# A change to a kernel

A Trainium2 kernel in raw Bass. Each change is traced through the code before it is run; then its result is given, and at the end why.

## The inputs

The reference program's inputs, by name, type and shape:

~~~text
x: float32 [8, 100, 512]
ctx_1024: float32 [8, 722, 512]
mask_BxS2_bk0: bool [8, 722]
L0_ffn_gate: float32 [512, 16]
L0_ffn_W1: float32 [16, 512, 1024]
L0_ffn_b1: float32 [16, 1024]
L0_ffn_W2: float32 [16, 1024, 512]
L0_ffn_b2: float32 [16, 512]
L1_xattn_ln_x_g: float32 [512]
L1_xattn_ln_x_b: float32 [512]
L1_xattn_ln_l_g: float32 [512]
L1_xattn_ln_l_b: float32 [512]
L1_xattn_q_gamma: float32 [64]
L1_xattn_k_gamma: float32 [64]
L1_xattn_W_q: float32 [512, 512]
L1_xattn_W_kv: float32 [512, 1024]
L1_xattn_W_out: float32 [512, 512]
L1_xattn_b_out: float32 [512]
L1_ffn_Wg: float32 [4, 512]
L1_ffn_bg: float32 [4]
L1_ffn_Wi: float32 [2048, 512]
L1_ffn_Wo: float32 [512, 2048]
L1_ffn_A: float32 [4, 4, 512]
L1_ffn_B: float32 [4, 2048, 4]
~~~

## The kernel

This version passes the check below. Parts that the changes do not touch are left out, as marked.

~~~python
import numpy as np
import concourse.bass as bass
from concourse import mybir
from contextlib import ExitStack
FP32 = mybir.dt.float32
BF16 = mybir.dt.bfloat16
FP16 = mybir.dt.float16
I32 = mybir.dt.int32
U32 = mybir.dt.uint32
ALU = mybir.AluOpType
ACT = mybir.ActivationFunctionType
AX = mybir.AxisListType.X
B, S, D = 8, 100, 512
C = 722
P = 128
KD = D // P
# ... lines 17 to 32 left out
XT = B * S
Q = P // 2
DQ = D // 2
# ... lines 36 to 43 left out
def allocator(nc, ctx):
# ... lines 45 to 49 left out
    def sb(name, shape, dt=FP32):
        return ctx.enter_context(nc.sbuf_tensor(name, shape, dt))
    def pb(name, shape):
# ... lines 53 to 55 left out
        bank = ctx.enter_context(nc.psum_tensor(name, [P, 512], FP32))[0:shape[0], 0:n]
        return bank if len(shape) == 2 else bank.rearrange("p (a b) -> p a b", b=shape[2])
    def sem(name):
        used.append(nc.alloc_semaphore(name))
        return used[-1]
# ... lines 61 to 67 left out
def keep_awake(pe, bank, square, n):
    for i in range(n):
        pe.matmul(bank[:, 0:P], square[:, :], square[:, :], start=True, stop=True)
def distances(nc, io, res):
    ctx = ExitStack()
    with ctx:
        sb, pb, sem = allocator(nc, ctx)
        x_sb, ident = res["x"], res["ident"]
        ones = res["ones"]
        xl = res["Wmem"][0:S, 0:B * D].rearrange("p (b d) -> p b d", d=D)
# ... lines 78 to 82 left out
        lens = res["Wmem"][0:S, B * D:B * D + B * S].rearrange("p (b s) -> p b s", s=S)
# ... lines 84 to 144 left out
        def _(sp):
            for g in range(B // 2):
                sp.dma_start(x_sb[:, 2 * g:2 * g + 2, :], io["x"][2 * g:2 * g + 2].rearrange("b s d -> s b d")).then_inc(x_in[g], 16)
# ... lines 148 to 196 left out
        def _(dve):
            link = make_linker(dve, res["dve_chain"])
            dve.memset(d2[:, :, :, :], 0.0).then_inc(zf, 1)
            for g in range(B // 2):
                bs = slice(2 * g, 2 * g + 2)
                dve.wait_ge(x_in[g], 16)
                layernorm_stats(link, dve, x_sb[:, bs, :], stats[:, bs, :], mv[:, bs, :], 2)
# ... lines 204 to 206 left out
                for b in (2 * g, 2 * g + 1):
                    dve.tensor_scalar(xl[:, b, :], x_sb[:, b, :], mv[:, b, 0:1], rstd[:, b:b + 1],
# ... lines 209 to 234 left out
            link(dve.scalar_tensor_tensor(length[:, :], mv[:, :, 1], float(D), length[:, :], ALU.mult, ALU.mult))
# ... lines 236 to 346 left out
def warp(nc, io, res):
    ctx = ExitStack()
    with ctx:
        sb, pb, sem = allocator(nc, ctx)
        ctx_rows, fill, ident = res["ctx_rows"], res["fill"], res["ident"]
# ... lines 352 to 371 left out
        gap_whole, blend_whole = [pb(f"gap{j}", [P, D]) for j in range(2)], [pb(f"blend{j}", [P, D]) for j in range(2)]
# ... lines 373 to 375 left out
        pidx_bank, pfil_bank = [pb(f"pidx{i}", [P, D]) for i in range(2)], [pb(f"pfil{i}", [P, D]) for i in range(2)]
        pidx, pfil = [bank[:, 0:2] for bank in pidx_bank], [bank[:, 0:KC] for bank in pfil_bank]
        whole = res["Wmem"]
        kept = whole[:, 0:B * D].rearrange("p (b d) -> p b d", d=D)
# ... lines 380 to 484 left out
        def read_index(act, b):
            act.wait_ge(idx_mm, b + 1)
            act.copy(idxf[:, b:b + 1], pidx[b % 2][:, 0:1])
            act.copy(t128[:, b:b + 1], pidx[b % 2][:, 1:2])
            act.copy(fill[:, b, :], pfil[b % 2][0:S, :]).then_inc(idx_rd, 1)
# ... lines 490 to 515 left out
        def scales(pool):
            pool.wait_ge(summed, B)
            pool.tensor_scalar(mean[:, :], total[:, :], -1.0 / D, None, ALU.mult).then_inc(mean_ok, 1)
            pool.wait_ge(squared0, B)
            pool.tensor_scalar(square[:, :], square[:, :], 1.0 / D, EPS, ALU.mult, ALU.add).then_inc(var_ok, 1)
# ... lines 521 to 542 left out
        def products(pe, n, parts):
# ... lines 544 to 551 left out
            for i in parts:
                bank, c, k = (kbank, vbank)[i // KD][u], i // KD * D, i % KD
                ins = pe.matmul(bank[:, :], lnT[u][:, k, :], Wkv[:, k, c:c + D], start=k == 0, stop=k == KD - 1)
            if parts[-1] == 2 * KD - 1:
                ins.then_inc(kv_mm, 1)
        def keep_keys(act, n):
# ... lines 558 to 560 left out
            act.copy(keys[n % 2], kbank[n % 2][:, :]).then_inc(k_ok, 1)
        def keep_values(act, n):
            if n >= 2:
                act.wait_ge(v_out[n % 2], 16 * (n // 2))
            act.copy(vals[n % 2], vbank[n % 2][:, :]).then_inc(v_ok, 1)
# ... lines 566 to 607 left out
        def keep_keys_T(act, n):
# ... lines 609 to 611 left out
            act.copy(keysT[n % 2], turned_n[:, :]).then_inc(keyT_ok, 1)
# ... lines 613 to 640 left out
        def keep_path(act, i):
            q0, q1 = copies[i]
            act.wait_ge(scanned_r, ST - q0)
            act.copy(path[:, :, q0:q1].rearrange("p a s -> p s a"), walk[:, q0:q1, NC - 2:0:-2]).then_inc(path_ok, 1)
# ... lines 645 to 790 left out
        ins = dve.bn_stats(stats[:, i, :], src[:, i, :])
    link(ins)
    for i in range(n):
        ins = dve.bn_aggr(mv[:, i, :], stats[:, i, :])
# ... lines 795 to 806 left out
def route(nc, io, res):
    ctx = ExitStack()
    with ctx:
        sb, pb, sem = allocator(nc, ctx)
        x_sb, ctx_rows, ident, ones = res["x"], res["ctx_rows"], res["ident"], res["ones"]
        NPF = 2
        pathb = res["pathb"]
        pathf = res["cost_mem"][:, B * D:B * D + NPF * CT * S].rearrange("p (t s) -> p t s", s=S)
        gate_w = sb("gate_w", [P, KD, E_N])
        xn = res["cost_mem"][0:S, 0:B * D].rearrange("p (b d) -> p b d", d=D)
# ... lines 817 to 827 left out
        before, all_rows = sb("before", [S, S], BF16), sb("all_rows", [S, S], BF16)
# ... lines 829 to 849 left out
        px_whole = [pb(f"px{i}", [P, D]) for i in range(2)]
# ... lines 851 to 863 left out
        def _(sp):
# ... lines 865 to 873 left out
            for b in range(B):
                sp.wait_ge(xn_ok, b + 1)
                sp.dma_start(res["sum_d"][b * S:(b + 1) * S, :], x_sb[:, b, :]).then_inc(kept_rows, 16)
# ... lines 877 to 879 left out
        def _(pool):
# ... lines 881 to 902 left out
            for i, to in enumerate((res["xg_sb"][:, 0, 0:DQ], res["xg_sb"][:, 1, 0:DQ], res["xg_sb"][:, 0, DQ:D])):
# ... lines 904 to 964 left out
        def _(act):
# ... lines 966 to 987 left out
            act.copy(kept_same, same)
            act.wait_ge(in_ok, TOPK)
            act.copy(kept_tile, in_tile)
        @block.vector
        def _(dve):
# ... lines 993 to 1020 left out
            for b in range(B):
# ... lines 1022 to 1025 left out
                dve.tensor_tensor(x_sb[:, b, :], x_sb[:, b, :], px[b % 2][:, :], ALU.add).then_inc(x_ok, 1)
# ... lines 1027 to 1029 left out
                link(dve.bn_stats(stats[:, b, :], x_sb[:, b, :]))
# ... lines 1031 to 1034 left out
                dve.tensor_scalar(xn[:, b, :], x_sb[:, b, :], mv[:, b, 0:1], rstd[:, b:b + 1], ALU.subtract, ALU.mult).then_inc(xn_ok, 1)
# ... lines 1036 to 1088 left out
def expert_parts(io, res, sb, sem, bank):
    x_sb, ident = res["x"], res["ident"]
    W1 = [res["W_first"], res["shared"][:, 0:KD * H].rearrange("p (k h) -> p k h", h=H)]
    W2 = [res["W_second"], res["shared"][:, KD * H:2 * KD * H].rearrange("p (j d) -> p j d", d=D)]
    HH, JH = H // 2, HJ // 2
# ... lines 1094 to 1097 left out
    raw, y_last, y_more = pieces[:, 2, 0:DQ], pieces[:, 2, DQ:D], pieces[:, 3, 0:DQ]
    b2 = [pieces[:, 4, u * DQ:(u + 1) * DQ] for u in range(2)]
    xT = pieces[:, 5, 0:KD * Q].rearrange("p (k s) -> p k s", s=Q)
    first_rows, rows, ahead = xg[:, 0, 0:DQ], xg[:, 1, 0:DQ], xg[:, 0, DQ:D]
    from_row, to_more, to_last = (sb(n, [P, 1], I32) for n in ("from_row", "to_more", "to_last"))
    pa = [bank[0][:, 0:DQ], bank[1][:, 0:DQ]]
    pt, px, py = bank[2:4], bank[4][:, 0:DQ], bank[5][:, 0:DQ]
    turned = [(i, n, half, (2 * i + n) + JH * half) for i in range(2) for n in range(2) for half in range(2)]
# ... lines 1106 to 1114 left out
    pgate = bank[6][:, 0:3 * CHUNKS]
# ... lines 1116 to 1125 left out
    def expert_sp(sp):
# ... lines 1127 to 1140 left out
        sp.dma_start(res["bout"][:, :], io["bout"].rearrange("(o d) -> o d", o=1).broadcast_to([S, D])).then_inc(res["vec_in"], 16)
# ... lines 1142 to 1157 left out
        for b in range(B):
            sp.dma_start(x_sb[:, b, :], res["sum_d"][b * S:(b + 1) * S, :]).then_inc(x_back[b], 16)
    def expert_pe(pe):
# ... lines 1161 to 1179 left out
        def second_layer(c, w):
            pe.wait_ge(py_rd, c)
            for i, n, half, j in turned:
# ... lines 1183 to 1237 left out
    def expert_act(act):
        def keep_rows(c):
            act.wait_ge(xt_mm, c + 2)
            act.wait_ge(a_mm[1], c + 1)
            act.copy(xT.rearrange("p (h m) s -> p m h s", h=2), px.rearrange("p (m h s) -> p m h s", m=2, h=2)).then_inc(xt_ok, 1)
        def pass_on(c):
            act.wait_ge(xg_in[2], 16 * c + 16)
            act.copy(rows, ahead).then_inc(rows_ok, 1)
            act.copy(from_row[:, :], res["gidx"][:, bass.ds(c + 3, 1)]).then_inc(from_ok, 1)
        act.wait_ge(xt_mm, 1)
        act.copy(xT.rearrange("p (h m) s -> p m h s", h=2), px.rearrange("p (m h s) -> p m h s", m=2, h=2)).then_inc(xt_ok, 1)
        act.wait_ge(a_mm[0], 1)
        act.copy(pre[:, 0:DQ], pa[0]).then_inc(a_rd[0], 1)
# ... lines 1251 to 1253 left out
        with act.Fori(0, E_N - 1, 2) as e:
            for u in range(2):
                c0, c1 = chunks_of(act, e + u)
                with act.Fori(c0 + 1, c1 + 1) as c:
                    act.wait_ge(t_mm, 2 * c - 1)
                    for i, n, half, j in turned[0:JH]:
# ... lines 1260 to 1263 left out
                    act.copy(pre[:, 0:DQ], pa[0]).then_inc(a_rd[0], 1)
                    keep_rows(c)
                    pass_on(c)
    def expert_dve(dve):
        def keep_second(c):
            dve.wait_ge(a_mm[1], c + 1)
            dve.tensor_copy(pre[:, DQ:D], pa[1]).then_inc(a_rd[1], 1)
        def hidden(c, e):
            dve.wait_ge(t_mm, 2 * c)
            for i, n, half, j in turned[JH:]:
# ... lines 1274 to 1339 left out
def attend(nc, io, res):
    ctx = ExitStack()
    with ctx:
        sb, pb, sem = allocator(nc, ctx)
        x_sb, ident, lat, att = res["x"], res["ident"], res["lat"], res["att"]
# ... lines 1345 to 1362 left out
        vc = part(B * D).rearrange("p (b d) -> p b d", d=D)
# ... lines 1364 to 1368 left out
        bank = [pb(f"ba{i}", [P, D]) for i in range(8)]
        turn_b, val_b, qk_b, sum_b = bank[0:2], bank[2:4], bank[4:7], bank[7]
        bs = [bank[4 + i][0:S, 0:NK] for i in range(4)]
        bp = [bank[i][:, 0:4 * S].rearrange("p (t s) -> p t s", s=S) for i in range(2)]
        bo = bank[2:4]
# ... lines 1374 to 1386 left out
        last_out, expert_sp, expert_pe, expert_act, expert_pool, expert_dve = expert_parts(io, res, sb, sem, bank)
        full_sp, full_pe, full_act, full_pool, full_dve = full_batches(io, res, sb, sem, bank, qT[:, :, :].rearrange("p k n -> p (k n)"))
# ... lines 1389 to 1414 left out
        def _(pool):
# ... lines 1416 to 1435 left out
            for b in range(B):
                pool.wait_ge(lat_ok, b + 1)
                pool.tensor_tensor(x_sb[:, b, :], x_sb[:, b, :], bout[:, :], ALU.add).then_inc(xb_ok, 1)
# ... lines 1439 to 1444 left out
        def _(pe):
# ... lines 1446 to 1452 left out
            def value_rows(b):
# ... lines 1454 to 1458 left out
                for k in range(KD):
                    ins = pe.matmul(val_b[b % 2][0:S, :], lnT[:, k, b * S:(b + 1) * S], Wkv[:, k, D:2 * D], start=k == 0, stop=k == KD - 1)
# ... lines 1461 to 1533 left out
            def turn_x(b, i):
# ... lines 1535 to 1537 left out
                for k in range(KD):
                    ins = pe.transpose(bank[i][:, k * P:k * P + S], xn[:, b % 2, k * P:(k + 1) * P], ident[0:S, 0:S])
                ins.then_inc(x_mm, 1)
            def logits(b, i):
# ... lines 1542 to 1546 left out
                for k in range(KD):
                    ins = pe.matmul(bank[i][0:S, 0:E_L + ER], xT[:, k, b * S:(b + 1) * S], res["WgA"][:, k, :], start=k == 0, stop=k == KD - 1)
                ins.then_inc(l_mm, 1)
            def low_T():
# ... lines 1551 to 1553 left out
                for b in range(HB):
                    ins = pe.transpose(bank[0][:, b * S:(b + 1) * S], res["low"][:, b, :], ident[0:S, 0:S])
                ins.then_inc(lt_mm, 1)
            def spread_weights(k):
# ... lines 1558 to 1563 left out
                pe.matmul(bank[1 - k][:, 0:NH2], res["ones"][0:S, :], res["wdiag"][k].rearrange("p b s -> p (b s)"), start=True, stop=True).then_inc(wb_mm, 1)
# ... lines 1565 to 1620 left out
        def _(act):
# ... lines 1622 to 1661 left out
            def keep_x(b, i):
                act.wait_ge(x_mm, b + 1)
                act.wait_ge(v_mm, B)
                act.activation(xT[:, :, b * S:(b + 1) * S], bank[i][:, :].rearrange("p (k s) -> p k s", k=KD)[:, :, 0:S],
# ... lines 1666 to 1695 left out
            for p in range(PAIRS + PB):
# ... lines 1697 to 1701 left out
                if p == TAIL + 1:
                    act.wait_ge(lt_mm, 1)
                    act.activation(lowT[:, 0:NH2], bank[0][:, 0:NH2], ACT.Copy).then_inc(lt_ok, 1)
                if p == TAIL + 2:
                    act.wait_ge(wb_mm, 2)
                    act.activation(wb[1][:, 0:NH2], bank[0][:, 0:NH2], ACT.Copy).then_inc(wb_ok[1], 1)
# ... lines 1708 to 1717 left out
        def _(dve):
            link = make_linker(dve, res["dve_chain"])
            def variances(m):
                for b in (2 * m, 2 * m + 1):
                    dve.wait_ge(x_back[b], 16)
                    ins = dve.bn_stats(stats[:, b, :], x_sb[:, b, :])
# ... lines 1724 to 1728 left out
            def normalise(m):
                dve.wait_ge(root_ok, m + 1)
                link(dve.reciprocal(rstd[:, 2 * m:2 * m + 2], rstd[:, 2 * m:2 * m + 2]))
                for b in (2 * m, 2 * m + 1):
                    dve.tensor_scalar(lat[:, b, :], x_sb[:, b, :], mv[:, b, 0:1], rstd[:, b:b + 1], ALU.subtract, ALU.mult).then_inc(lat_ok, 1)
# ... lines 1734 to 1776 left out
            def add_x(b):
                dve.wait_ge(w_mm, b + 1)
                dve.wait_ge(xb_ok, b + 1)
                dve.scalar_tensor_tensor(x_sb[:, b, :], bo[b % 2][0:S, :], few[0:S, b:b + 1], x_sb[:, b, :], ALU.mult, ALU.add).then_inc(out_ok, 1)
            def moments(b):
                dve.wait_ge(out_ok, b + 1)
                link(dve.bn_stats(res["stats_f"][:, b, :], x_sb[:, b, :]))
                dve.bn_aggr(res["mv_f"][:, b, :], res["stats_f"][:, b, :]).then_inc(mv_ok, 1)
            def norm_x(b):
# ... lines 1786 to 1789 left out
                dve.tensor_scalar(xn[:, b % 2, :], x_sb[:, b, :], res["mv_f"][:, b, 0:1], res["rs"][:, b:b + 1], ALU.subtract, ALU.mult).then_inc(xn_ok, 1)
            def keep_logits(b, i):
# ... lines 1792 to 1794 left out
                dve.tensor_tensor(res["lga"][:, b, :], bank[i][0:S, 0:E_L + ER], res["bgx"], ALU.add).then_inc(lg_ok, 1)
            for i in range(4):
                lowest(i)
            for p in range(PAIRS + PB):
# ... lines 1799 to 1827 left out
                if p == TAIL + 1:
                    dve.wait_ge(wb_mm, 1)
                    dve.tensor_copy(wb[0][:, 0:NH2], bank[1][:, 0:NH2]).then_inc(wb_ok[0], 1)
            keep_logits(NORMED - 1, 0)
def full_batches(io, res, sb, sem, bank, spare_cols):
# ... lines 1833 to 1837 left out
    ident, x_sb = res["ident"], res["x"]
# ... lines 1839 to 1849 left out
    q, o = part(D)[0:S, :], part(D)[0:S, :]
# ... lines 1851 to 1857 left out
    bt, b0, b1, p0, p1, bo = bank[0:6]
# ... lines 1859 to 1880 left out
    def full_pe(pe):
        def body(b, r):
# ... lines 1883 to 1890 left out
            def turned(dst, src, rr):
# ... lines 1892 to 1902 left out
            for t in range(NT):
                turn(turned(bt, rows[0:KR[t], t, :], KR[t]))
            for t in range(NT):
                for w in (Wkv[:, :, 0:D], Wkv[:, :, D:2 * D]):
                    turn(times(b0[0:KR[t], :], lambda k: lnT[:, k, cols[t]:cols[t] + KR[t]], w))
            turn(times(b0[0:S, :], lambda k: lnT[:, k, C:NKD], Wq))
            for t in range(NT):
                turn(turned(bt, rows[0:KR[t], t, :], KR[t]))
            turn(turned(bt, q[:, :], S))
# ... lines 1912 to 1928 left out
            turn(turned(bt, o[:, :], S))
# ... lines 1930 to 1953 left out
    def full_dve(dve):
# ... lines 1955 to 1959 left out
        def body(b, r):
# ... lines 1961 to 1975 left out
            dve.tensor_copy(rows[0:S, CT, :], x_sb[:, bass.ds(b, 1), :].rearrange("p o d -> p (o d)"))
# ... lines 1977 to 2003 left out
            def unit(x, rr):
                xh = x.rearrange("p (h d) -> p h d", d=DH)
                dve.tensor_tensor(sc[0:S, 0:D] if rr == S else prT[0:rr, 0:6, :].rearrange("p t s -> p (t s)")[:, 0:D], x, x, ALU.mult)
                sq = (sc[0:S, 0:D] if rr == S else prT[0:rr, 0:6, :].rearrange("p t s -> p (t s)")[:, 0:D]).rearrange("p (h d) -> p h d", d=DH)
# ... lines 2008 to 2034 left out
            for h in range(HEADS):
                take()
                for i, bank in enumerate((b0, b1)):
                    dve.tensor_tensor_reduce(out=sc[:, i * HALF:(i + 1) * HALF], in0=bank[0:S, 0:HALF], in1=bias[:, i * HALF:(i + 1) * HALF],
# ... lines 2039 to 2060 left out
            dve.tensor_tensor(x_sb[:, bass.ds(b, 1), :].rearrange("p o d -> p (o d)"), x_sb[:, bass.ds(b, 1), :].rearrange("p o d -> p (o d)"), b0[0:S, :], ALU.add)
# ... lines 2062 to 2066 left out
F, E_L, R_L = 2048, 4, 4
FJ = F // P
# ... lines 2069 to 2081 left out
    res["topi"] = part(B * 8)[0:S, :].bitcast(U32).rearrange("p (b c) -> p b c", b=B)
    res["topf"] = part(B * 8)[0:S, :].rearrange("p (b c) -> p b c", b=B)
    res["hot"] = [part(B * E_L)[0:S, :].rearrange("p (b e) -> p b e", b=B) for k in range(2)]
    res["lmax"], res["lsum"], res["rs"] = (part(B)[0:S, :] for i in range(3))
    res["iota_f"], res["bgx"], res["minus_half"] = part(E_L)[0:S, :], part(E_L + ER)[0:S, :], part(1)[0:S, :]
    res["mv_f"] = part(B * 2)[0:S, :].rearrange("p (b c) -> p b c", b=B)
    res["stats_f"] = part(B * 6)[0:S, :].rearrange("p (b c) -> p b c", b=B)
    res["WgA"] = part(KD * (E_L + ER)).rearrange("p (k c) -> p k c", k=KD)
    res["xn_f"] = res["tiles"][0:S, 0:2, :]
    res["Wi"] = [res["Wmem"][:, k * F:(k + 1) * F] for k in range(KD - 1)] + [res["tiles"][:, 4:8, :].rearrange("p t d -> p (t d)")]
class head_parts:
    def __init__(self, res):
        self.res = res
        self.sub_ok, self.exp_ok = res["head_sub"], res["head_exp"]
    def rows(self, name, g):
        return self.res[name][:, g * B // 2:(g + 1) * B // 2]
    def wide(self, name, g):
        return self.rows(name, g).unsqueeze(2).broadcast_to([S, B // 2, E_L])
    def largest(self, dve, link, g):
        score, lga = self.rows("score", g)[:, :, 0:E_L], self.rows("lga", g)[:, :, 0:E_L]
        link(dve.tensor_reduce(self.rows("lmax", g), lga, AX, ALU.max))
        dve.tensor_tensor(score, lga, self.wide("lmax", g), ALU.subtract).then_inc(self.sub_ok, 1)
    def exp(self, act, g):
        score = self.rows("score", g)[:, :, 0:E_L]
        act.wait_ge(self.sub_ok, g + 1)
        act.activation(score, score, ACT.Exp).then_inc(self.exp_ok, 1)
    def shares(self, dve, link, g):
        score = self.rows("score", g)[:, :, 0:E_L]
        dve.wait_ge(self.exp_ok, g + 1)
        link(dve.tensor_reduce(self.rows("lsum", g), score, AX, ALU.add))
        link(dve.reciprocal(self.rows("lsum", g), self.rows("lsum", g)))
        link(dve.tensor_tensor(score, score, self.wide("lsum", g), ALU.mult))
    def two_best(self, dve, link, g):
        score, top, topi = (self.rows(n, g) for n in ("score", "top", "topi"))
        for b in range(B // 2):
            ins = dve.max(top[:, b, :], score[:, b, :])
        link(ins)
        for b in range(B // 2):
            ins = dve.max_index(topi[:, b, :], top[:, b, :], score[:, b, :])
        link(ins)
    def one_hot(self, dve, link, g):
        topf, hot = self.rows("topf", g), [h[:, g * B // 2:(g + 1) * B // 2, :] for h in self.res["hot"]]
        link(dve.tensor_copy(topf, self.rows("topi", g)))
        for k in range(2):
            ins = dve.tensor_tensor(hot[k], self.res["iota_f"].unsqueeze(1).broadcast_to([S, B // 2, E_L]),
                                    topf[:, :, k:k + 1].broadcast_to([S, B // 2, E_L]), ALU.is_equal)
        link(ins)
        link(dve.tensor_tensor(hot[1], hot[1], hot[0], ALU.subtract))
    def low_rank(self, dve, g):
        for b in range(g * B // 2, (g + 1) * B // 2):
            for k in range(2):
                ins = dve.tensor_tensor(self.res["low"][:, b, :].rearrange("p (u k c) -> p u k c", u=2, k=2)[:, :, k, 0:ER].rearrange("p u (e r) -> p u e r", r=R_L),
                                        self.res["lga"][:, b, E_L:E_L + ER].rearrange("p (e r) -> p e r", r=R_L).unsqueeze(1).broadcast_to([S, 2, E_L, R_L]),
                                        self.res["hot"][k][:, b, :].unsqueeze(1).unsqueeze(3).broadcast_to([S, 2, E_L, R_L]), ALU.mult)
        return ins
    def weight_diag(self, dve, ident, g, k):
        return dve.tensor_tensor(self.res["wdiag"][k], ident[0:S, 0:S].unsqueeze(1).broadcast_to([S, B // 2, S]),
                                 self.rows("top", g)[:, :, k:k + 1].broadcast_to([S, B // 2, S]), ALU.mult)
def feed_forward(nc, io, res):
    ctx = ExitStack()
    with ctx:
        sb, pb, sem = allocator(nc, ctx)
        x_sb, ident, ones = res["x"], res["ident"], res["ones"]
        Wi, xn, xT, lowT, wb = res["Wi"], res["xn_f"], res["xT"], res["lowT"], res["wb"]
        tiles = res["tiles"]
        WoT, Bt = tiles[:, 8:8 + FJ, :], tiles[:, 8 + FJ:12 + FJ, :].rearrange("p t d -> p (t d)")
        NT4 = XT // 2
        room = tiles[:, 12 + FJ:SLOT_TILES + 2, :].rearrange("p t d -> p (t d)")
        h1, h2, hs = ([room[:, i * NT4:(i + 1) * NT4] for i in r] for r in (range(4), range(4, 6), range(6, 10)))
        outT = [sb(f"outT{k}", [P, NT4]) for k in range(KD)]
        LAST = B - 1
        head = head_parts(res)
        NBK, NPAIR = 4, FJ
        BACK_AT = FJ // 2 + 2
        bank = [pb(f"bf{i}", [P, 512]) for i in range(NBK)]
        acc = [pb(f"acc{i}", [P, 512]) for i in range(4)]
        turned = [bank[2 * (BACK_AT + b - 1) % NBK] for b in range(B // 2)] + bank
        w_in, wo_in = sem("wf_in"), [sem(f"wo_in{c}") for c in range(4)]
        (mv_ok, rs_step, rs_ok, xn_ok, t_mm, t_ok, l_mm, low_ok, lt_mm, lt_ok, rep_ok, wb_mm, wb_ok,
         base_mm, read1, d_mm, read2, hs_ok, acc_mm, acc_rd, out_s) = (sem("f_" + n) for n in (
# ... lines 2162 to 2167 stand in the diff
            for i in range(4):
# ... lines 2169 to 2178 stand in the diff
            pool.wait_ge(mv_ok, 1)
            pool.tensor_scalar(rs, res["mv_f"][:, LAST, 1:2], EPS, None, ALU.add).then_inc(rs_step, 1)
            pool.wait_ge(rs_step, 1)
            pool.tensor_tensor(rs, rs, res["minus_half"][:, 0:1], ALU.pow).then_inc(rs_ok, 1)
            for i in range(2 * FJ):
                pool.wait_ge(read2, i + 1)
                if i >= 4:
                    pool.wait_ge(acc_mm, i - 3)
                pool.tensor_tensor(hs[i % 4][:, :], h1[i % 4][:, :], h2[i % 2][:, :], ALU.add).then_inc(hs_ok, 1)
        @block.scalar
        def _(act):
            act.wait_ge(t_mm, 1)
            act.activation(xT[:, :, LAST * S:B * S], acc[0][:, :].rearrange("p (k s) -> p k s", k=KD)[:, :, 0:S], ACT.Copy).then_inc(t_ok, 1)
            head.exp(act, 1)
            act.wait_ge(lt_mm, 1)
            act.activation(lowT[:, NT4:XT], acc[2][:, 0:NT4], ACT.Copy).then_inc(lt_ok, 1)
# ... lines 2195 to 2206 stand in the diff
                pe.wait_ge(xn_ok, 1)
                for k in range(KD):
                    ins = pe.transpose(acc[0][:, k * P:k * P + S], xn[:, LAST % 2, k * P:(k + 1) * P], ident[0:S, 0:S])
                ins.then_inc(t_mm, 1)
            def logits_last():
                pe.wait_ge(t_ok, 1)
                for k in range(KD):
                    ins = pe.matmul(acc[1][0:S, 0:E_L + ER], xT[:, k, LAST * S:B * S], res["WgA"][:, k, :], start=k == 0, stop=k == KD - 1)
                ins.then_inc(l_mm, 1)
            def low_T():
                pe.wait_ge(low_ok, 1)
                for b in range(B // 2, B):
                    ins = pe.transpose(acc[2][:, (b % 4) * S:(b % 4 + 1) * S], res["low"][:, b, :], ident[0:S, 0:S])
                ins.then_inc(lt_mm, 1)
            def spread_weights(k):
                pe.wait_ge(rep_ok, k + 1)
                pe.matmul(acc[3 * (1 - k)][:, 0:NT4], ones[0:S, :], res["wdiag"][k].rearrange("p b s -> p (b s)"), start=True, stop=True).then_inc(wb_mm, 1)
            def base_x(i):
                g, f = i // FJ, i % FJ
                if i == 0:
                    pe.wait_ge(res["wi_in"], 16 * KD)
                if i >= NBK:
                    pe.wait_ge(read2, i - NBK + 1)
                for k in range(KD):
                    pe.matmul(bank[i % NBK][:, 0:NT4], Wi[k][:, f * P:(f + 1) * P], xT[:, k, g * NT4:(g + 1) * NT4], start=k == 0, stop=False)
                if i == 0:
                    turn_last()
                if i == 1:
                    logits_last()
                if i == 4:
                    low_T()
                if i == 5:
                    spread_weights(0)
                    spread_weights(1)
            def base(i):
                g, f = i // FJ, i % FJ
                r = 64 * (i % 2)
                if i == 0:
                    pe.wait_ge(w_in, 64)
                if i == FJ:
                    pe.wait_ge(lt_ok, 1)
                pe.matmul(bank[i % NBK][:, 0:NT4], Bt[r:r + ER, f * P:(f + 1) * P], lowT[r:r + ER, g * NT4:(g + 1) * NT4],
                          start=False, stop=True).then_inc(base_mm, 1)
            def second(i):
                g, f = i // FJ, i % FJ
                r = 64 * (i % 2) + 32
                pe.wait_ge(read1, i + 1)
                pe.matmul(bank[i % NBK][:, 0:NT4], Bt[r:r + ER, f * P:(f + 1) * P], lowT[r:r + ER, g * NT4:(g + 1) * NT4],
                          start=False, stop=True, skip_group_check=True).then_inc(d_mm, 1)
            def down(i):
                g, f = i // FJ, i % FJ
                pe.wait_ge(hs_ok, i + 1)
                if i == 0:
                    pe.wait_ge(wb_ok, 2)
                    pe.wait_ge(lt_ok, 1)
                if g == 0 and f % 4 == 0:
                    pe.wait_ge(wo_in[f // 4], 16)
                if g and f == 0:
                    pe.wait_ge(kept_act, 2)
                    pe.wait_ge(kept_dve, 2)
                for k in range(KD):
# ... lines 2268 to 2283 stand in the diff
                    pe.wait_ge(acc_rd, q - BACK_AT)
                if q < NPAIR:
                    for i in pair:
                        base_x(i)
                if q < NPAIR:
                    for i in pair:
                        base(i)
# ... lines 2291 to 2303 stand in the diff
            link(dve.bn_stats(res["stats_f"][:, LAST, :], x_sb[:, LAST, :]))
            dve.bn_aggr(res["mv_f"][:, LAST, :], res["stats_f"][:, LAST, :]).then_inc(mv_ok, 1)
            dve.wait_ge(rs_ok, 1)
            dve.tensor_scalar(xn[:, LAST % 2, :], x_sb[:, LAST, :], res["mv_f"][:, LAST, 0:1], res["rs"][:, LAST:B], ALU.subtract, ALU.mult).then_inc(xn_ok, 1)
            def second_head():
                dve.wait_ge(l_mm, 1)
                link(dve.tensor_tensor(res["lga"][:, LAST, :], acc[1][0:S, 0:E_L + ER], res["bgx"], ALU.add))
                head.largest(dve, link, 1)
                weigh(0, 0)
                weigh(1, 0)
                head.shares(dve, link, 1)
                head.two_best(dve, link, 1)
                head.one_hot(dve, link, 1)
                head.low_rank(dve, 1).then_inc(low_ok, 1)
                for k in range(2):
                    head.weight_diag(dve, ident, 1, k).then_inc(rep_ok, 1)
            def weigh(i, k):
                g = i // FJ
                if i == FJ and k == 0:
                    dve.wait_ge(wb_ok, 2)
                dve.wait_ge((base_mm, d_mm)[k], i + 1)
                if i >= (4, 2)[k]:
# ... lines 2326 to 2333 stand in the diff
                dve.wait_ge(back_mm, b + 1)
                dve.tensor_tensor(x_sb[:, b, :], x_sb[:, b, :], turned[b][0:S, :], ALU.add).then_inc(acc_rd, 1)
            for q in range(NPAIR + 1):
                if q:
                    weigh(2 * q - 2, 1)
                    weigh(2 * q - 1, 1)
                if q == 0:
                    second_head()
                elif q < NPAIR:
# ... lines 2343 to 2354 stand in the diff
        sb, pb, sem = allocator(nc, ctx)
        res = dict(scratch)
        res["x"] = sb("x_res", [S, B, D])
        res["ident"] = sb("ident", [P, P])
        res["ones"] = sb("ones", [P, P])
        res["idx_k"], res["pos"] = sb("idx_k", [P, B], I32), sb("pos_k", [P, CT, B])
        res["fill"] = sb("fill", [S, B, KC], BF16)
        res["edge"] = sb("edge", [P, B + 1])
        res["xg_sb"] = sb("xg_sb", [P, NG, D])
        res["gidx"], res["oidx"] = (res["xg_sb"][:, 2, i * NTB:(i + 1) * NTB].bitcast(I32) for i in range(2))
        res["gate_s"] = res["xg_sb"][:, 2, 2 * NTB:3 * NTB]
        res["Wmem"] = sb("Wmem", [P, 2 * KD * H])
        res["W_first"] = res["Wmem"][:, 0:KD * H].rearrange("p (k h) -> p k h", h=H)
        res["W_second"] = res["Wmem"][:, KD * H:2 * KD * H].rearrange("p (j d) -> p j d", d=D)
        res["w1_in"], res["w2_in"] = [sem(f"w1_in{u}") for u in range(2)], [sem(f"w2_in{u}") for u in range(2)]
        res["xg_in"] = [sem(f"xg_in{i}") for i in range(NG)]
        res["table"] = sb("table", [S, 2 * (E_N + 1)], I32)
        res["flag"], res["runs"], res["few"] = sb("flags", [P, B + 1], I32), sb("runs_n", [P, B + 1], I32), sb("few", [P, B])
        res["wi_in"], res["head_sub"], res["head_exp"] = sem("wi_in"), sem("head_sub"), sem("head_exp")
        res["wkv_in"], res["wq_in"], res["wo_in"], res["vec_in"] = sem("wkv_att"), sem("wq_att"), sem("wo_att"), sem("vec_in")
        res["x_back"] = [sem(f"x_back{b}") for b in range(B)]
        res["c_in"] = sem("c_in")
        res["rows_in"] = [sem(f"rows_in{b}") for b in range(B)]
        res["path_in"] = [sem(f"path_in{b}") for b in range(B)]
        res["p_out"] = [sem(f"p_out{b}") for b in range(B)]
        res["dve_chain"] = [sem("dve_chain"), 0]
        res["sel"] = res["Wmem"][:, 0:B * CT * KC // 2].bitcast(BF16).rearrange("p (b t c) -> p b t c", t=CT, c=KC)
        with ExitStack() as rows:
            res["cost_mem"] = rows.enter_context(nc.sbuf_tensor("cost_mem", [P, (BL + 1) * ST], FP32))
            distances(nc, io, res)
            res["reach_mem"] = rows.enter_context(nc.sbuf_tensor("reach_mem", [P, (ST + 1) * (BL + 1)], FP32))
            res["ctx_rows"] = rows.enter_context(nc.sbuf_tensor("ctx_rows", [P, B * CT, D], FP32))
            res["path_sb"] = res["ctx_rows"][:, (B - 1) * CT:B * CT, :].rearrange("p t d -> p (t d)")[:, 0:BL * ST // 2].bitcast(BF16).rearrange("p (a s) -> p a s", s=ST)
            res["pathb"] = res["reach_mem"][:, 0:B * CT * S // 2].bitcast(BF16).rearrange("p (t s) -> p t s", s=S)
            with nc.sbuf_tensor("keysT1", [P, D], FP32) as keysT1:
                res["keysT1"] = keysT1
                warp(nc, io, res)
            route(nc, io, res)
        res["kbias"] = sb("kbias", [S, B, NK])
        res["att"] = sb("att", [P, B, D])
        res["tiles"] = sb("tiles", [P, SLOT_TILES + 2, KD * P])
        res["lat"] = res["tiles"][0:S, 0:B, :]
        res["shared"] = sb("shared", [P, 2 * KD * H])
        share_head(res)
        first, second = res["W_first"], res["W_second"]
        res["Wkv"], res["Wq"], res["Wo"] = first[:, :, :], second[:, 0:KD, :], second[:, KD:2 * KD, :]
        res["vec"], res["qk_scale"], res["bout"] = sb("vec", [P, 4, KD]), sb("qk_scale", [P, 1]), sb("bout", [S, D])
        res["gammas"] = sb("gammas", [P, 2])
        attend(nc, io, res)
        feed_forward(nc, io, res)
def kernel(**inputs):
    import numpy as _np
    import concourse.bacc as _bacc
    from concourse import mybir as _mybir
    from concourse.bass_utils import run_bass_kernel_spmd as _run
    nc = _bacc.Bacc("TRN2", target_bir_lowering=False, num_devices=1)
    ctx_rows = _np.ascontiguousarray(inputs["ctx_1024"])
    arrays = {"x": _np.ascontiguousarray(inputs["x"]), "ctx": ctx_rows,
              "gate": _np.ascontiguousarray(inputs["L0_ffn_gate"]),
              "W1": _np.ascontiguousarray(inputs["L0_ffn_W1"]), "W2": _np.ascontiguousarray(inputs["L0_ffn_W2"]),
              "b2": _np.ascontiguousarray(inputs["L0_ffn_b2"]),
              "b1T": _np.ascontiguousarray(inputs["L0_ffn_b1"].reshape(16, 8, 128).transpose(2, 0, 1)).reshape(128, 128),
              "maskT": _np.ascontiguousarray(inputs["mask_BxS2_bk0"].T),
              "mask": _np.ascontiguousarray(inputs["mask_BxS2_bk0"]),
              "vec": _np.ascontiguousarray(_np.stack([inputs["L1_xattn_ln_" + n] for n in ("x_g", "x_b", "l_g", "l_b")])
                                           .reshape(4, 4, 128).transpose(2, 0, 1)),
              "gammas": _np.ascontiguousarray(_np.stack([_np.concatenate([inputs["L1_xattn_" + n]] * 2) for n in ("q_gamma", "k_gamma")], 1)),
              "Wq": _np.ascontiguousarray(inputs["L1_xattn_W_q"]), "Wkv": _np.ascontiguousarray(inputs["L1_xattn_W_kv"]),
              "Wout": _np.ascontiguousarray(inputs["L1_xattn_W_out"]), "bout": _np.ascontiguousarray(inputs["L1_xattn_b_out"]),
              "WgA": _np.ascontiguousarray(_np.concatenate([inputs["L1_ffn_Wg"], _np.asarray(inputs["L1_ffn_A"]).reshape(16, 512)]).T),
              "bg": _np.ascontiguousarray(inputs["L1_ffn_bg"]), "WiT": _np.ascontiguousarray(inputs["L1_ffn_Wi"].T),
              "WoT": _np.ascontiguousarray(inputs["L1_ffn_Wo"].T),
              "Bt": _np.ascontiguousarray(_np.asarray(inputs["L1_ffn_B"]).transpose(0, 2, 1)).reshape(16, 2048),
              "ctxT": _np.ascontiguousarray(_np.concatenate([ctx_rows.transpose(0, 2, 1)[:, :, t::6] for t in range(6)], axis=2))}
    io = {n: nc.dram_tensor("in_" + n, a.shape, _mybir.dt.from_np(a.dtype), kind="ExternalInput").ap() for n, a in arrays.items()}
    io["out"] = nc.dram_tensor("out", (8, 100, 512), FP32, kind="ExternalOutput").ap()
    sc = {"dist": nc.dram_tensor("dist", (8, CP, ST), FP32, kind="Internal").ap(),
          "xn_d": nc.dram_tensor("xn_d", (XT, D), FP32, kind="Internal").ap(),
          "sum_d": nc.dram_tensor("sum_d", (XT + P, D), FP32, kind="Internal").ap(),
          "k_d": nc.dram_tensor("k_d", (8, P, D), FP32, kind="Internal").ap(),
          "v_d": nc.dram_tensor("v_d", (8, P, D), FP32, kind="Internal").ap(),
# ... lines 2436 to 2439 left out
~~~

## The check

Each version is built for the chip and then run in the instruction-level simulator with its race detector on. The run must end, and the outputs must be finite and agree with the reference within bounds. A version can fail by a data race, a semaphore race, a deadlock, NaN or inf, wrong values, a read of memory that it has not written, or a refusal by the build. The simulator fills memory that was never written with NaN and refuses most reads of bytes that still belong to an earlier tile. The race detector takes semaphore waits and drains, with what follows from them, as order. Queue order serves between TensorE's matmuls and transposes, except in the row-tile case below; on another engine it does not order a compute instruction's write after an earlier compute instruction's read, whatever the distance. It also counts as data races, when nothing orders them, two engines on one PSUM bank and 32-partition quadrant, reads included; two matmuls from different row tiles of one tiling mode into one bank and quadrant; and two Pool instructions in which different Q7 cores both read or both write the same 16 partitions, the cores being counted from each operand's start partition. A wait on an engine's compute instruction covers its earlier compute instructions. Most reads of SBUF or PSUM bytes last written under another tensor's name are refused, padding included.

## Change 1, to the kernel above

~~~diff
--- before.py
+++ after.py
@@ -2162,6 +2162,7 @@
              "mv_ok", "rs_step", "rs_ok", "xn_ok", "t_mm", "t_ok", "l_mm", "low_ok", "lt_mm", "lt_ok",
              "rep_ok", "wb_mm", "wb_ok", "base_mm", "read1", "d_mm", "read2", "hs_ok", "acc_mm", "acc_rd", "out_s"))
         kept_act, kept_dve, back_mm = sem("f_kept_act"), sem("f_kept_dve"), sem("f_back_mm")
+        last_mm, part_mm = sem("f_last_mm"), sem("f_part_mm")
         block = ctx.enter_context(nc.Block())
         @block.sync
         def _(sp):
@@ -2169,10 +2170,14 @@
                 sp.dma_start(Bt[32 * i:32 * i + ER, :], io["Bt"]).then_inc(w_in, 16)
             for c in range(4):
                 sp.dma_start(WoT[:, 4 * c:4 * c + 4, :], io["WoT"][4 * c * P:(4 * c + 4) * P, :].rearrange("(j p) d -> p j d", p=P)).then_inc(wo_in[c], 16)
-            for b in range(B):
+            for b in range(B // 2):
                 sp.wait_ge(acc_rd, b + 1)
                 sp.dma_start(io["out"][b], x_sb[:, b, :]).then_inc(out_s, 16)
-            sp.wait_ge(out_s, 16 * B)
+            for k in range(KD):
+                sp.wait_ge(acc_rd, B // 2 + k + 1)
+                sp.dma_start(io["out"][B // 2:B, :, k * P:(k + 1) * P].rearrange("b s d -> s b d"),
+                             x_sb[:, B // 2:B, k * P:(k + 1) * P]).then_inc(out_s, 16)
+            sp.wait_ge(out_s, 16 * (B // 2 + KD))
         @block.gpsimd
         def _(pool):
             rs = res["rs"][:, LAST:B]
@@ -2195,12 +2200,13 @@
             for k in range(2):
                 act.wait_ge(wb_mm, k + 1)
                 act.activation(wb[k][:, NT4:XT], acc[3 * (1 - k)][:, 0:NT4], ACT.Copy).then_inc(wb_ok, 1)
-            for g in range(2):
-                act.wait_ge(acc_mm, FJ * (g + 1))
-                if g:
-                    act.wait_ge(back_mm, 4)
-                for k in (0, 2):
-                    act.copy(outT[k][:, :], acc[k][:, 0:NT4]).then_inc(kept_act, 1)
+            act.wait_ge(acc_mm, FJ)
+            for k in (0, 2):
+                act.copy(outT[k][:, :], acc[k][:, 0:NT4]).then_inc(kept_act, 1)
+            act.wait_ge(back_mm, 4)
+            for k in (0, 1, 3):
+                act.wait_ge(last_mm, k + 1)
+                act.copy(outT[k][:, :], acc[k][:, 0:NT4]).then_inc(kept_act, 1)
         @block.tensor
         def _(pe):
             def turn_last():
@@ -2268,16 +2274,32 @@
                     ins = pe.matmul(acc[k][:, 0:NT4], WoT[:, f, k * P:(k + 1) * P], hs[i % 4][:, :], start=f == 0, stop=f == FJ - 1)
                 ins.then_inc(acc_mm, 1)
             def turn_back(b):
-                if b % 4 == 0:
-                    pe.wait_ge(kept_act, 2 * (b // 4) + 2)
-                    pe.wait_ge(kept_dve, 2 * (b // 4) + 2)
-                if b < B // 2:
-                    pe.wait_ge(read2, 2 * (BACK_AT + b - 1) + 1)
-                if b == B // 2:
-                    pe.wait_ge(acc_rd, B // 2)
+                if b == 0:
+                    pe.wait_ge(kept_act, 2)
+                    pe.wait_ge(kept_dve, 2)
+                pe.wait_ge(read2, 2 * (BACK_AT + b - 1) + 1)
                 for k in range(KD):
                     ins = pe.transpose(turned[b][0:S, k * P:(k + 1) * P], outT[k][:, (b % 4) * S:(b % 4 + 1) * S], ident[:, :])
                 ins.then_inc(back_mm, 1)
+            def down_last():
+                pe.wait_ge(hs_ok, 2 * FJ)
+                for k in range(KD):
+                    for f in (FJ - 2, FJ - 1):
+                        ins = pe.matmul(acc[k][:, 0:NT4], WoT[:, f, k * P:(k + 1) * P], hs[(FJ + f) % 4][:, :], start=False, stop=f == FJ - 1)
+                    ins.then_inc(last_mm, 1)
+                    if k:
+                        turn_part(k - 1)
+                turn_part(KD - 1)
+            def turn_part(k):
+                if k == 0:
+                    pe.wait_ge(acc_rd, B // 2)
+                if k == 2:
+                    pe.wait_ge(kept_dve, 3)
+                else:
+                    pe.wait_ge(kept_act, (3, 4, 0, 5)[k])
+                for b in range(B // 2, B):
+                    ins = pe.transpose(bank[k][0:S, (b % 4) * P:(b % 4 + 1) * P], outT[k][:, (b % 4) * S:(b % 4 + 1) * S], ident[:, :])
+                ins.then_inc(part_mm, 1)
             for q in range(NPAIR + 2):
                 pair = (2 * q, 2 * q + 1)
                 if 0 <= q - 1 - BACK_AT < B // 2:
@@ -2291,13 +2313,12 @@
                 if 1 <= q <= NPAIR:
                     for i in pair:
                         second(i - 2)
-                if q >= 2:
+                if 2 <= q <= NPAIR:
                     down(2 * q - 4)
                     if 0 <= q - BACK_AT < B // 2:
                         turn_back(q - BACK_AT)
                     down(2 * q - 3)
-            for b in range(B // 2, B):
-                turn_back(b)
+            down_last()
         @block.vector
         def _(dve):
             link = make_linker(dve, res["dve_chain"])
@@ -2326,8 +2347,8 @@
                     dve.wait_ge(hs_ok, i - (3, 1)[k])
                 dve.scalar_tensor_tensor((h1[i % 4], h2[i % 2])[k][:, :], bank[i % NBK][:, 0:NT4], 0.0, wb[k][:, g * NT4:(g + 1) * NT4],
                                          ALU.max, ALU.mult).then_inc((read1, read2)[k], 1)
-            def keep_out(g):
-                dve.wait_ge(acc_mm, FJ * (g + 1))
+            def keep_first():
+                dve.wait_ge(acc_mm, FJ)
                 for k in (1, 3):
                     dve.tensor_copy(outT[k][:, :], acc[k][:, 0:NT4]).then_inc(kept_dve, 1)
             def finish(b):
@@ -2343,12 +2364,16 @@
                     weigh(2 * q, 0)
                     weigh(2 * q + 1, 0)
                 if q == BACK_AT - 1:
-                    keep_out(0)
+                    keep_first()
                 if 0 <= q - BACK_AT < B // 2:
                     finish(q - BACK_AT)
-            keep_out(1)
-            for b in range(4, B):
-                finish(b)
+            for k in range(KD):
+                if k == 1:
+                    dve.wait_ge(last_mm, 3)
+                    dve.tensor_copy(outT[2][:, :], acc[2][:, 0:NT4]).then_inc(kept_dve, 1)
+                dve.wait_ge(part_mm, k + 1)
+                dve.tensor_tensor(x_sb[:, B // 2:B, k * P:(k + 1) * P], x_sb[:, B // 2:B, k * P:(k + 1) * P],
+                                  bank[k][0:S, :].rearrange("p (b d) -> p b d", d=P), ALU.add).then_inc(acc_rd, 1)
 def build(nc, io, scratch):
     ctx = ExitStack()
     with ctx:
~~~

### Trace

1. Hunks in order.
 - Two new semaphores, `last_mm` and `part_mm`.
 - SP: batches 0..3 still leave one by one. Batches 4..7 leave in four column slices of 128, gated by `acc_rd` 5..8, with a final wait on `out_s`.
 - ACT: the copies of `acc[0]`, `acc[2]` for half 0 stay. For half 1 it copies `acc[0]`, `acc[1]`, `acc[3]`, each gated by `last_mm`.
 - PE: `turn_back` keeps only b 0..3. New `down_last` and `turn_part` cover i = 30, 31 and the transposes of batches 4..7 into `bank[0..3]`.
 - PE loop: `down` runs only for `2 <= q <= NPAIR`.
 - DVE: `keep_first` replaces `keep_out(0)`. The tail copies `acc[2]` and does four column-slice adds.

2. Constants: FJ = 16, NPAIR = 16, BACK_AT = 10, NT4 = 400, KD = 4, NBK = 4. Does every i still get its down product? At q = 2 the loop runs down(0), down(1); at q = 10 down(16), down(17); at q = 16 down(28), down(29). q = 17 now does nothing: `q < NPAIR` is false, `1 <= q <= NPAIR` is false, and q-11 = 6 is outside range(4). The remaining i = 30, 31 have f = 14, 15. `down_last` uses `hs[(FJ + f) % 4]`: 30 % 4 = 2, 31 % 4 = 3, matching Pool's `hs[i % 4]`. All 32 are covered exactly once.

3. Flags: half 1 opened each `acc[k]` with start at f = 0 in down(16). `down_last` has start=False and stop at f = 15. Each `acc[k]` is its own [P, 512] fp32 bank, and no `first_mm` write goes to an acc bank in between, because `turn_back` writes `bank[2]` or `bank[0]`. The sums therefore keep accumulating. Swapping the k and f loops changes no per-bank order.

4. `acc_mm` now ends at 30. Does any wait ask for more? Pool waits `acc_mm` at i - 3, at most 28 for i = 31. ACT and `keep_first` wait for 16. The removed `FJ * (g + 1)` with g = 1 was the waiter for 32, and both copies of it are gone. `back_mm` now ends at 4; ACT asks for 4, and `finish` runs only for b 0..3 with b + 1 up to 4. No stranded wait.

5. Inputs of `down_last`: `pe.wait_ge(hs_ok, 2 * FJ)` needs all 32 Pool adds, each after `read2`, i + 1. WoT rows f = 14, 15 are in chunk 3, whose `wo_in[3]` PE waited for in down(12). Both are ordered.

6. Running the tail for deadlock.
 - PE: acc[0] done, `last_mm` = 1; acc[1] done, `last_mm` = 2; turn_part(0) waits `acc_rd` 4 and `kept_act` 3.
 - DVE supplies `acc_rd` 4 from finish(3) at q = 13. ACT, after `back_mm` 4 and `last_mm` 1, copies acc[0], so `kept_act` = 2 + 1 = 3. Then `part_mm` = 1.
 - PE: acc[2] done, `last_mm` = 3; turn_part(1) waits `kept_act` 4, from ACT's copy of acc[1] after `last_mm` 2. `part_mm` = 2.
 - PE: acc[3] done, `last_mm` = 4; turn_part(2) waits `kept_dve` 3. DVE at k = 0 waits `part_mm` 1 and adds; at k = 1 it waits `last_mm` 3 and copies acc[2], so `kept_dve` = 3. Neither needs turn_part(2).
 - turn_part(3) waits `kept_act` 5, from ACT's third pass: k = 3 waits `last_mm` 4. Then `part_mm` = 4.
 No cycle; the tuple `(3, 4, 0, 5)` matches the ACT order 0, 1, 3.

7. Could the copies overwrite `outT` while `turn_back` reads it? ACT waits `back_mm` 4, incremented by the last transpose of turn_back(3), which covers earlier PE reads. For outT[1] and outT[3], whose earlier writer was DVE, the chain is `kept_dve` 2 to PE to `back_mm`. For outT[2], written first by ACT and now by DVE, `dve.wait_ge(last_mm, 3)` follows all turn_back work on PE, and PE itself had waited `kept_act` 2. Both write orders hold.

8. Could ACT or DVE read `acc[k]` while PE writes that bank? `last_mm` k + 1 sits on the f = 15 matmul of bank k, the last PE write to it. ACT reads acc[0], acc[1], acc[3], DVE reads acc[2], so no two readers share one either. The Trainium skill's PSUM page counts any two engines on one bank and quadrant as a collision; here each access is separated by bank or by a semaphore.

9. `turn_part` writes `bank[k]`. Who read these last? Banks 0..3 were read by weigh(28..31, 1) on DVE, incrementing `read2` to 32; Pool waited for that before `hs_ok` 32; PE waited for `hs_ok` 32. `finish` reads banks 2, 0, 2, 0, covered by the `acc_rd` 4 wait in turn_part(0), which precedes the rest in PE order. DVE reads bank k only after `part_mm` k + 1, while PE is then in bank k + 1 or an acc bank. Since `second` finished before its read, the row-tiled matmuls at rows 32 and 96 are complete before the full transposes. Ordered.

10. `turn_back` lost its b = 4 waits, whose roles pass to turn_part(0) and the kept waits. For b 0..3 the `read2` wait is unchanged: b = 0 gives 19, the reader of bank 18 % 4 = 2. In the loop, PE at q = 11..14 still waits `acc_rd` 1..4 before refilling.

11. Shapes. Transpose input outT[k][:, 100-wide slice] is [128, 100], identity [128, 128], output [100, 128] at columns 128 * (b % 4): four disjoint blocks fill 512 columns. A start in one clears bits, not data, per the skill's PSUM page, and nothing accumulates. The add takes x_sb[:, 4:8, 128k..] as [100, 4, 128] and `bank[k][0:S, :]` as [100, 4, 128]: only one PSUM input, SBUF output, all fp32 from partition 0. Mapping: outT[k] rows are feature columns 128k + r and columns are tokens (b % 4) * 100 + s, so block b lands on batch 4 + b % 4, slice k. Correct.

12. Do the adds overwrite x_sb[:, 7, :] while earlier DVE reads remain unordered? The reads are bn_stats and the xn `tensor_scalar`. The latter increments `xn_ok`, which PE waits on in turn_last; DVE then waits `part_mm`. This orders the write after them, with bn_stats earlier on the same engine covered.

13. Output DMA: `acc_rd` reaches 4 + k + 1 on slice k's add, and only DVE increments it. Later adds touch other columns, so a slice in flight is not disturbed. Source [100, 4, 128] matches the rearranged destination; all four slices cover batches 4..7. The final count 16 * (4 + 4) = 128 equals eight DMAs of 16. The waits reach the full sum, so the shared `out_s` is unambiguous.

14. Weighing: no stranded count, cycle or unordered access was found. The riskiest new access is the transposes into `bank[k]` after DVE's last reads; it is closed by `pe.wait_ge(hs_ok, 2 * FJ)` together with `pe.wait_ge(acc_rd, B // 2)`. The two added semaphores are the only new resources, and the total in use is not visible. The forecast is a pass.

Verdict before the run: it passes the check (chance of passing: 92 in 100).

### Result

The version passed the check. It also gave the right result on a Trainium2 chip.

## Why change 1 passed

A near version failed with a data race:

~~~text
PsumBankConflict: PSUM bank conflict (core 0): PE WRITE(bf0) and the earlier DVE READ(bf0) both use PSUM bank 0, partitions 0-31, and nothing orders them: the earlier instruction is DVE instruction #1757 and engine PE is only synchronized with DVE instructions through #1756.
Prior Instruction I-10155 : DVE TensorTensor wait:S[f_part_mm]>=2 out=[dt.float32@x_res_set+2048:[[4096, 100], [1, 256]]] in=[dt.float32@x_res_set+2048:[[4096, 100], [1, 256]], dt.float32@bf0_set:[[512, 100], [1, 256]]] op=AluOpType.add  update:S[f_part_rd]++1
[cut]
~~~

From that version to this one (the hunks that bear on the fault; 3 others are left out):

~~~diff
--- before.py
+++ after.py
@@ -2305,5 +2299,5 @@
                     pe.wait_ge(kept_act, (3, 4, 0, 5)[k])
                 for b in range(B // 2, B):
-                    ins = pe.transpose(turned[b][0:S, k * P:(k + 1) * P], outT[k][:, (b % 4) * S:(b % 4 + 1) * S], ident[:, :])
+                    ins = pe.transpose(bank[k][0:S, (b % 4) * P:(b % 4 + 1) * P], outT[k][:, (b % 4) * S:(b % 4 + 1) * S], ident[:, :])
                 ins.then_inc(part_mm, 1)
             for q in range(NPAIR + 2):
@@ -2374,12 +2368,11 @@
                 if 0 <= q - BACK_AT < B // 2:
                     finish(q - BACK_AT)
-            dve.wait_ge(last_mm, 3)
-            dve.tensor_copy(outT[2][:, :], acc[2][:, 0:NT4]).then_inc(kept_dve, 1)
-            dve.wait_ge(part_mm, 2)
-            for b in range(B // 2, B):
-                dve.tensor_tensor(x_sb[:, b, 0:PAST], x_sb[:, b, 0:PAST], turned[b][0:S, 0:PAST], ALU.add).then_inc(part_rd, 1)
-            dve.wait_ge(part_mm, KD)
-            for b in range(B // 2, B):
-                dve.tensor_tensor(x_sb[:, b, PAST:D], x_sb[:, b, PAST:D], turned[b][0:S, PAST:D], ALU.add).then_inc(acc_rd, 1)
+            for k in range(KD):
+                if k == 1:
+                    dve.wait_ge(last_mm, 3)
+                    dve.tensor_copy(outT[2][:, :], acc[2][:, 0:NT4]).then_inc(kept_dve, 1)
+                dve.wait_ge(part_mm, k + 1)
+                dve.tensor_tensor(x_sb[:, B // 2:B, k * P:(k + 1) * P], x_sb[:, B // 2:B, k * P:(k + 1) * P],
+                                  bank[k][0:S, :].rearrange("p (b d) -> p b d", d=P), ALU.add).then_inc(acc_rd, 1)
 def build(nc, io, scratch):
     ctx = ExitStack()
~~~

The easiest break was PE transposing into a PSUM bank that DVE is still adding from. `turn_part` writes `bank[k][0:S, (b % 4) * P:(b % 4 + 1) * P]`, so slice k of batches 4..7 fills bank k alone. DVE reads `bank[k][0:S, :]` after `dve.wait_ge(part_mm, k + 1)`, and no later `turn_part` returns to bank k. No read-back semaphore is needed.

The near version wrote slice k of batch b into `turned[b][0:S, k * P:(k + 1) * P]`, and `turned[4]` is `bank[0]`, named bf0. Every `turn_part` thus touched all four banks. DVE began its half-width adds at `part_mm` 2, while slices 2 and 3 were still due in the same banks. The message names that add: wait `f_part_mm` >= 2, reading bf0, update `f_part_rd`. PE was synchronized only through DVE instruction #1756, likely the `outT[2]` copy behind `kept_dve` 3; the add is #1757. The PE write is likely in `turn_part(2)`. By the message, no PE wait ordered that write after the add, so its `f_part_rd` increment had not been waited for.

The columns were disjoint, but the rule is per bank and 32-partition quadrant. The check states it, the message applies it, and the skill's PSUM page says such collisions raise a hardware error even at disjoint columns.

The trace in hindsight. The forecast was right. Steps 8 and 9 decided it: step 8 cleared the `acc` banks, step 9 the `bank[k]` transposes.

Step 9 is false in "while PE is then in bank k + 1 or an acc bank". `turn_part(3)` waits only for `kept_act` 5, so with k = 1 PE may be in bank 3, which is bank k + 2, while DVE still adds from bank 1. The conclusion stands, because after `part_mm` k + 1 no PE write enters bank k.

The result settles the doubt left by step 14 over the two added semaphores and the semaphore total: the version built and ran. No step drew its verdict from left-out lines.

To carry over. When PSUM evacuation is split into pieces that overlap further TensorE writes, check that each piece read lies in a bank and quadrant that no unordered TensorE write still targets; disjoint columns of one bank do not suffice.
